# A change to a kernel

A Trainium2 kernel in Tile for eight cores. Each change is traced through the code before it is run; then its result is given, and at the end why.

## The inputs

From the reference program:

~~~python
kernel_name = 'mk_sandwich_d2_jaxref_r8_893c63'
~~~

The reference program's inputs, by name, type and shape, before any split over the cores:

~~~text
L0_attn_x: bfloat16 [4, 512, 256]
L0_attn_A_log: bfloat16 [256, 16]
L0_attn_D: bfloat16 [256]
L0_attn_W_xproj: bfloat16 [96, 256]
L0_attn_W_dt: bfloat16 [256, 64]
L0_attn_b_dt: bfloat16 [256]
L0_ffn_gamma: bfloat16 [256]
L0_ffn_beta: bfloat16 [256]
L0_ffn_weight: bfloat16 [256, 256]
L0_ffn_bias: bfloat16 [256]
L0_ffn_alpha: bfloat16 [256]
L1_attn_W_delta: bfloat16 [256, 128]
L1_attn_W_dt: bfloat16 [128, 256]
L1_attn_b_dt: bfloat16 [256]
L1_attn_W_B: bfloat16 [256, 16]
L1_attn_W_C: bfloat16 [256, 16]
L1_attn_A_log: bfloat16 [256, 16]
L1_attn_D: bfloat16 [256]
L1_ffn_gate_w: bfloat16 [16, 256]
L1_ffn_w1: bfloat16 [16, 176, 256]
L1_ffn_w2: bfloat16 [16, 256, 176]
L1_ffn_w3: bfloat16 [16, 176, 256]
L1_ffn_sw1: bfloat16 [352, 256]
L1_ffn_sw2: bfloat16 [256, 352]
L1_ffn_sw3: bfloat16 [352, 256]
~~~

## The kernel

This version passes the check below.

~~~python
from concourse import mybir
from concourse import replica_groups as rg
from concourse.masks import make_identity
F32 = mybir.dt.float32
BF = mybir.dt.bfloat16
I32 = mybir.dt.int32
HF = mybir.dt.float16
AF = mybir.ActivationFunctionType
ALU = mybir.AluOpType
ET = mybir.EngineType
EPS = 1e-5
NG = 8
SEG = 130
def input_shard_spec():
    return {}
def kernel(tc, ins, outs):
    nc = tc.nc
    V, S, P, T = nc.vector, nc.scalar, nc.gpsimd, nc.tensor
    out = outs[0]
    with (
        tc.sbuf_pool(name="const", bufs=1) as cst,
        tc.sbuf_pool(name="work", bufs=2) as wk,
        tc.psum_pool(name="big", bufs=2) as pbig,
        tc.psum_pool(name="misc", bufs=2) as pmisc,
        tc.psum_pool(name="acc", bufs=2) as pacc,
        tc.manual_schedule(),
    ):
        st_in = [[cst.tile([128, 32], HF, name=f"sti{l}{c}") for c in range(2)] for l in range(2)]
        st_out = [[cst.tile([128, 32], HF, name=f"sto{l}{c}") for c in range(2)] for l in range(2)]
        og = cst.tile([128, 8, 2, 256], BF, name="og")
        WG = [cst.tile([128, 8, 768], BF, name=f"wg{s}") for s in range(3)]
        shared = [st_in[l][c][:] for l in range(2) for c in range(2)] + [og[:]] + [w[:] for w in WG]
        xs2 = cst.tile([128, 2, 256], BF, name="xs2")
        xs = [xs2[:, c, :] for c in range(2)]
        w1n = cst.tile([128, 3, 256], BF, name="w1n")
        w3n = cst.tile([128, 3, 256], BF, name="w3n")
        w2n = cst.tile([128, 2, 384], BF, name="w2n")
        def arms(engines):
            for arm in tc.SwitchCoreId(engines, n=128):
                yield arm.logical, arm.logical % 8, arm.node_id_4
        S.preload_act_table_set("natural_log_exp_and_others")
        x_in = ins["L0_attn_x"]
        for _, r, _n in arms([ET.SP]):
            b, q = r // 2, r % 2
            nc.sync.dma_start(
                out=xs2[:], in_=x_in[b].rearrange("(c q p) d -> q p c d", c=2, q=2)[q]
            )
        def load(shape, src, name, dt=BF):
            t = cst.tile(shape, dt, name=name)
            nc.sync.dma_start(out=t[:], in_=src)
            return t
        def brow(src, name):
            return load([128, 256], src[:].unsqueeze(0).broadcast_to([128, 256]), name)
        wx = load([96, 256], ins["L0_attn_W_xproj"][:, :], "wx")
        wdt0 = load([128, 2, 64], ins["L0_attn_W_dt"][:, :].rearrange("(k p) r -> p k r", p=128), "wdt0")
        al0 = load([128, 2, 16], ins["L0_attn_A_log"][:, :].rearrange("(k p) n -> p k n", p=128), "al0")
        bd0 = load([1, 256], ins["L0_attn_b_dt"][:].unsqueeze(0), "bd0")
        al1 = load([128, 2, 16], ins["L1_attn_A_log"][:, :].rearrange("(k p) n -> p k n", p=128), "al1")
        D0 = brow(ins["L0_attn_D"], "D0")
        fw = load([128, 2, 256], ins["L0_ffn_weight"][:, :].rearrange("(k p) i -> p k i", p=128), "fw")
        gbr = cst.tile([4, 128], BF, name="gbr")
        nc.sync.dma_start(out=gbr[0:2, :], in_=ins["L0_ffn_gamma"][:].rearrange("(k p) -> k p", p=128))
        nc.sync.dma_start(out=gbr[2:4, :], in_=ins["L0_ffn_beta"][:].rearrange("(k p) -> k p", p=128))
        fbias = load([1, 256], ins["L0_ffn_bias"][:].unsqueeze(0), "fbias")
        alpha = brow(ins["L0_ffn_alpha"], "alpha")
        w1f = ins["L1_ffn_w1"][:, :, :].rearrange("e i d -> (e i) d")
        w3f = ins["L1_ffn_w3"][:, :, :].rearrange("e i d -> (e i) d")
        w2, sw1, sw2, sw3 = ins["L1_ffn_w2"], ins["L1_ffn_sw1"], ins["L1_ffn_sw2"], ins["L1_ffn_sw3"]
        for _, r, _n in arms([ET.SP]):
            j0 = r * 384
            nr = min(384, 2816 - j0)
            ns = nr // 128
            nc.sync.dma_start(out=w1n[:, 0:ns, :], in_=w1f[j0:j0 + nr, :].rearrange("(s p) d -> p s d", p=128))
            nc.sync.dma_start(out=w3n[:, 0:ns, :], in_=w3f[j0:j0 + nr, :].rearrange("(s p) d -> p s d", p=128))
            j = j0
            while j < j0 + nr:
                e = j // 176
                je = min((e + 1) * 176, j0 + nr)
                nc.sync.dma_start(
                    out=w2n[:, :, j - j0:je - j0],
                    in_=w2[e, :, j - e * 176:je - e * 176].rearrange("(k p) i -> p k i", p=128),
                )
                j = je
            if ns < 3:
                ms = (3 - ns) * 128
                nc.sync.dma_start(out=w1n[:, ns:3, :], in_=sw1[0:ms, :].rearrange("(s p) d -> p s d", p=128))
                nc.sync.dma_start(out=w3n[:, ns:3, :], in_=sw3[0:ms, :].rearrange("(s p) d -> p s d", p=128))
                nc.sync.dma_start(out=w2n[:, :, nr:384], in_=sw2[:, 0:ms].rearrange("(k p) i -> p k i", p=128))
        wdel = load([128, 2, 128], ins["L1_attn_W_delta"][:, :].rearrange("(k p) r -> p k r", p=128), "wdel")
        wdt1 = load([128, 256], ins["L1_attn_W_dt"][:, :], "wdt1")
        bd1 = load([1, 256], ins["L1_attn_b_dt"][:].unsqueeze(0), "bd1")
        wbc = cst.tile([128, 2, 32], BF, name="wbc")
        nc.sync.dma_start(out=wbc[:, :, 0:16], in_=ins["L1_attn_W_B"][:, :].rearrange("(k p) n -> p k n", p=128))
        nc.sync.dma_start(out=wbc[:, :, 16:32], in_=ins["L1_attn_W_C"][:, :].rearrange("(k p) n -> p k n", p=128))
        D1 = brow(ins["L1_attn_D"], "D1")
        gw = load([16, 256], ins["L1_ffn_gate_w"][:, :], "gw")
        s1n = load([96, 256], sw1[256:352, :], "s1n")
        s3n = load([96, 256], sw3[256:352, :], "s3n")
        s2n = load([128, 2, 96], sw2[:, 256:352].rearrange("(k p) i -> p k i", p=128), "s2n")
        idf = cst.tile([128, 128], F32, name="idf")
        idh = cst.tile([128, 128], HF, name="idh")
        idb = cst.tile([128, 128], BF, name="idb")
        epst = cst.tile([128, 2], F32, name="epst")
        P.memset(epst[:, 0:1], EPS)
        P.memset(epst[:, 1:2], EPS * EPS)
        make_identity(nc, idb[:])
        P.tensor_copy(idh[:], idb[:])
        P.tensor_copy(idf[:], idb[:])
        ones = cst.tile([1, 128], BF, name="ones")
        P.memset(ones[:], 1.0)
        zrow = cst.tile([1, 256], BF, name="zrow")
        P.memset(zrow[:], 0.0)
        NAA = 5
        aas = [cst.tile([128, NG, SEG], F32, name=f"aa{i}") for i in range(NAA)]
        bbs = [cst.tile([128, NG, SEG], HF, name=f"bb{i}") for i in range(NAA)]
        for i in range(NAA):
            P.memset(aas[i][:, :, 0:2], 0.0)
            P.memset(bbs[i][:, :, 0:1], 0.0)
        for l in range(2):
            for c in range(2):
                P.memset(st_in[l][c][:], 0.0)
        def mps(shape, dt=F32):
            return pmisc.tile(shape, dt, name="mps")
        with tc.collective(replica_groups=[list(range(8))], shared_outs=shared, sems=21) as cc:
            sst = {}
            si = 0
            for l in range(2):
                for c in range(2):
                    for g in range(4):
                        sst[l, c, g] = cc.sems[si]
                        si += 1
            s_out = cc.sems[si:si + 4]
            s_w = cc.sems[si + 4]
            for _, r, _n in arms([ET.Pool]):
                for l in range(2):
                    for c in range(2):
                        for g4 in range(4):
                            if r % 2 == 1 or c == 1:
                                cc.wait_inc(sst[l, c, g4], 16, acquire=[st_in[l][c][:, g4 * 8:(g4 + 1) * 8]])
            selE = cst.tile([16, 16, 176], HF, name="selE")
            def rstd_of(var_ap, scale=1.0, eps=0):
                r = wk.tile([128, 1], F32, name="rstd", bufs=8)
                S.activation(r[:], var_ap, AF.Ln, bias=epst[:, eps:eps + 1], scale=scale)
                S.activation(r[:], r[:], AF.Exp, scale=-0.5)
                return r
            def rstd_dve(var_ap):
                k = 0.703952253
                a = wk.tile([128, 1], F32, name="hv", bufs=4)
                b = wk.tile([128, 1], F32, name="hb", bufs=4)
                t = wk.tile([128, 1], F32, name="nt", bufs=4)
                r = wk.tile([128, 1], F32, name="rstd", bufs=8)
                V.tensor_scalar(a[:], var_ap, EPS, 1.0 / (k * k), ALU.add, ALU.mult)
                V.tensor_scalar(b[:], var_ap, EPS, 0.5, ALU.add, ALU.mult)
                V.tensor_scalar(r[:].bitcast(I32), a[:].bitcast(I32), -0.5, float(0x5F1FFFF9), ALU.mult, ALU.add)
                V.scalar_tensor_tensor(t[:], r[:], a[:], r[:], ALU.mult, ALU.mult)
                V.scalar_tensor_tensor(r[:], t[:], 2.38924456, r[:], ALU.subtract, ALU.mult)
                V.scalar_tensor_tensor(t[:], r[:], b[:], r[:], ALU.mult, ALU.mult)
                V.scalar_tensor_tensor(r[:], t[:], 1.5, r[:], ALU.subtract, ALU.mult)
                return r
            def stats(src):
                st = wk.tile([128, 6], F32, name="st", bufs=8)
                mv = wk.tile([128, 2], F32, name="mv", bufs=8)
                V.bn_stats(st[:], src)
                V.bn_aggr(mv[:], st[:])
                return mv
            def transposed(src16, name):
                ps = mps([128, 2, 128], HF)
                for k in range(2):
                    T.transpose(ps[:, k, :], src16[:, k * 128:(k + 1) * 128], idh[:])
                xT = wk.tile([128, 2, 128], HF, name=name, bufs=4)
                S.copy(xT[:], ps[:])
                return xT
            def neg_exp(al, name):
                a = cst.tile([128, 32], F32, name=name)
                S.activation(a[:], al[:].rearrange("p k n -> p (k n)"), AF.Exp)
                return a
            dg = [cst.tile([128, 32, 128], HF, name=f"dg{l}") for l in range(2)]
            wxT = cst.tile([128, 2, 96], BF, name="wxT")
            wdT0 = cst.tile([64, 256], BF, name="wdT0")
            pres = {}
            scr = [[nc.dram_tensor(f"scr{l}{c}", [24, 128], HF) for c in range(2)] for l in range(2)]
            done = 0
            def attn_pre(l, c, x):
                mv = stats(x)
                rs = rstd_of(mv[:, 1:2])
                yield (1.45, 0.65) if l else (0.5, 0.9)
                xh = wk.tile([128, 256], HF, name="xh")
                V.tensor_scalar(xh[:], x, mv[:, 0:1], rs[:], ALU.subtract, ALU.mult)
                xT = transposed(xh, "xT")
                if l == 0:
                    yield (0.2, 1.2)
                    ps = mps([96, 128])
                    for k in range(2):
                        T.matmul(ps[:], wxT[:, k, :], xT[:, k, :], start=(k == 0), stop=(k == 1))
                    pj = wk.tile([96, 128], HF, name="pj")
                    S.copy(pj[:], ps[:])
                    dtp, bc, base, rows = pj[0:64, :], pj[64:96, :], 64, pj[72:96, :]
                else:
                    ps = mps([128, 128])
                    for k in range(2):
                        T.matmul(ps[:], wdel[:, k, :], xT[:, k, :], start=(k == 0), stop=(k == 1))
                    dpt = wk.tile([128, 128], HF, name="dpt")
                    S.copy(dpt[:], ps[:])
                    ps2 = mps([32, 128])
                    for k in range(2):
                        T.matmul(ps2[:], wbc[:, k, :], xT[:, k, :], start=(k == 0), stop=(k == 1))
                    bct = wk.tile([32, 128], HF, name="bct")
                    S.copy(bct[:], ps2[:])
                    dtp, bc, base, rows = dpt[:], bct[:], 0, bct[8:32, :]
                if l == 0:
                    yield (0.5, 0.0)
                BC = [wk.tile([128, 16, 128], HF, name=f"bc{i}") for i in range(2)]
                first = l == 0 and c == 0
                if not first:
                    nc.sync.dma_start(out=scr[l][c][:, :], in_=rows[:])
                    nc.sync.dma_start(
                        out=BC[0][:, 8:16, :], in_=scr[l][c][0:8, :].unsqueeze(0).broadcast_to([128, 8, 128])
                    )
                    nc.sync.dma_start(
                        out=BC[1][:], in_=scr[l][c][8:24, :].unsqueeze(0).broadcast_to([128, 16, 128])
                    )
                wdT = wdT0 if l == 0 else wdt1
                bd = bd0 if l == 0 else bd1
                ps = mps([128, 2, 128])
                for k in range(2):
                    T.matmul(ps[:, k, :], bd[:, k * 128:(k + 1) * 128], ones[:], start=True, stop=False)
                    T.matmul(ps[:, k, :], wdT[:, k * 128:(k + 1) * 128], dtp, start=False, stop=True)
                e = wk.tile([128, 2, 128], F32, name="sp")
                S.activation(e[:], ps[:], AF.Abs)
                S.activation(e[:], e[:], AF.Exp, scale=-1.0)
                S.activation(e[:], e[:], AF.Ln, bias=1.0)
                def bcast(i, g):
                    pb = pbig.tile([128, NG, 128], F32, name="pb")
                    for n in range(NG):
                        row = base + i * 16 + g * NG + n
                        T.matmul(
                            pb[:, n, :], idh[base:base + 32, row:row + 1].broadcast_to([32, 128]), bc,
                            start=True, stop=True,
                        )
                    S.copy(BC[i][:, g * NG:(g + 1) * NG, :], pb[:])
                bcast(0, 0)
                yield (0.33, 4.3) if l else (0.0, 2.6)
                dt = wk.tile([128, 2, 128], HF, name="dt")
                V.scalar_tensor_tensor(dt[:], ps[:], 0.0, e[:], ALU.max, ALU.add)
                u = wk.tile([128, 2, 128], HF, name="u")
                V.tensor_tensor(u[:], dt[:], xT[:], ALU.mult)
                pres[l, c] = p = dict(dt=dt, u=u, B=BC[0], C=BC[1])
                p["ready"] = 1
                yield (0.5, 0.5)
                p["ready"] = 4
                if first:
                    bcast(0, 1)
                    yield (0.0, 0.0)
                    bcast(1, 0)
                    p["c0"] = True
                    yield (0.0, 0.5)
                    bcast(1, 1)
                p["c0"] = p["c"] = True
                yield (0.0, 2.0)
                xn = wk.tile([128, 256], F32, name="xn")
                P.tensor_scalar(xn[:], x, mv[:, 0:1], rs[:], ALU.subtract, ALU.mult)
                dx = wk.tile([128, 256], F32, name="dx")
                P.tensor_tensor(dx[:], xn[:], (D0, D1)[l][:], ALU.mult)
                p["dx"] = dx
            yps = {}
            STG = [(0, 0), (0, 1), (1, 0), (1, 1)]
            def can_prep(i):
                p = pres.get(STG[i // 4])
                return p is not None and p.get("ready", 0) > min(i % 2, 1)
            def prep(i):
                prep_a(i)
                if i != 15:
                    prep_b(i)
            def prep_b(i):
                p = pres[STG[i // 4]]
                k, g = divmod(i % 4, 2)
                bb = bbs[i % NAA]
                (V if i in (0, 1, 4, 8, 12) else P).tensor_tensor(
                    bb[:, :, 2:SEG],
                    p["u"][:, k, :].unsqueeze(1).broadcast_to([128, NG, 128]),
                    p["B"][:, g * NG:(g + 1) * NG, :],
                    ALU.mult,
                )
            def prep_a(i):
                l, c = STG[i // 4]
                p = pres[l, c]
                k, g = divmod(i % 4, 2)
                aa = aas[i % NAA]
                pd = pbig.tile([128, NG, 128], F32, name="pb")
                step = NG if i % 4 else NG // 2
                for n0 in range(0, NG, step):
                    for n in range(n0, n0 + step):
                        T.matmul(pd[:, n, :], dg[l][:, (i % 4) * NG + n, :], p["dt"][:, k, :], start=True, stop=True)
                    S.activation(aa[:, n0:n0 + step, 2:SEG], pd[:, n0:n0 + step, :], AF.Exp)
            def state_in(i):
                l, c = STG[i // 4]
                V.tensor_copy(
                    bbs[i % NAA][:, :, 1:2], st_in[l][c][:, (i % 4) * 8:(i % 4 + 1) * 8].unsqueeze(2)
                )
            def scan(i, h, hh, parts=2):
                l, c = STG[i // 4]
                if i % 4 == 0 and h == 0:
                    yps[l, c] = yp = pacc.tile([128, 256], F32, name="yp")
                    T.matmul(yp[:], zrow[:, 0:128], zrow[:], start=True, stop=False, skip_group_check=True)
                aa, bb = aas[i % NAA], bbs[i % NAA]
                w = slice(h * NG // parts, (h + 1) * NG // parts)
                V.tensor_tensor_scan(
                    hh[:, w, :].rearrange("p n t -> p (n t)"),
                    aa[:, w, :].rearrange("p n t -> p (n t)"),
                    bb[:, w, :].rearrange("p n t -> p (n t)"),
                    0.0, ALU.mult, ALU.add,
                )
            def state_out(i, hh):
                l, c = STG[i // 4]
                w = slice(i % 4 * 8, i % 4 * 8 + 8)
                so = st_out[l][c]
                V.tensor_copy(so[:, w].unsqueeze(2), hh[:, :, SEG - 1:SEG])
                for lg, r, node in arms([ET.Pool]):
                    dc = c if r % 2 == 0 else 1
                    if r % 2 == 0 or c == 0:
                        pi = rg.get_cc_xor_peer_info(lg, 1, node_id_4=node)
                        cc.remote_dma(
                            st_in[l][dc][:, w], so[:, w],
                            remote_sem=sst[l, dc, i % 4], pid=pi.peer_pid,
                            routing_id=pi.peer_routing_id, dma_engine_mask=pi.peer_dma_mask,
                        )
            def readout(i, hh):
                l, c = STG[i // 4]
                k, g = divmod(i % 4, 2)
                yp = yps[l, c]
                hc = wk.tile([128, NG, 128], HF, name="hc", bufs=3)
                (P if i in (2, 10) else V).tensor_tensor(hc[:], hh[:, :, 2:SEG], pres[l, c]["C"][:, g * NG:(g + 1) * NG, :], ALU.mult)
                late.append((i, yp, k, hc))
                if i % 4 == 3 and i != 11:
                    accumulate()
            late = []
            def finish_scans():
                l, c = STG[3]
                hh = wk.tile([128, NG, SEG], HF, name="hh", bufs=3)
                hc = wk.tile([128, NG, 128], HF, name="hc", bufs=3)
                for h in range(2):
                    scan(15, h, hh)
                    w = slice(h * NG // 2, (h + 1) * NG // 2)
                    V.tensor_tensor(
                        hc[:, w, :], hh[:, w, 2:SEG], pres[l, c]["C"][:, NG + h * NG // 2:NG + (h + 1) * NG // 2, :],
                        ALU.mult,
                    )
                    for n in range(h * NG // 2, (h + 1) * NG // 2):
                        T.matmul(
                            yps[l, c][:, 128:256], hc[:, n, :], idh[:], start=False,
                            stop=(n == NG - 1), skip_group_check=True,
                        )
                    if h:
                        state_out(15, hh)
            def accumulate():
                while late:
                    accumulate_one(*late.pop(0))
            def accumulate_one(i, yp, k, hc):
                for n in range(NG):
                    T.matmul(
                        yp[:, k * 128:(k + 1) * 128], hc[:, n, :], idh[:], start=False,
                        stop=(i % 4 == 3 and n == NG - 1), skip_group_check=True,
                    )
            def yout(l, c):
                y = wk.tile([128, 256], F32, name="y")
                V.tensor_tensor(y[:], yps[l, c][:], pres[l, c]["dx"][:], ALU.add)
                return y
            def residual(x, y_ap, name, res, outap=None, rstd=rstd_of):
                mv = stats(y_ap)
                rs = rstd(mv[:, 1:2])
                yield (1.0, 0.65) if rstd is rstd_of else (1.9, 0.0)
                t = wk.tile([128, 256], F32, name="rt")
                V.tensor_scalar(t[:], y_ap, mv[:, 0:1], rs[:], ALU.subtract, ALU.mult)
                if outap is None:
                    xo = wk.tile([128, 256], F32, name=name, bufs=1)
                    V.tensor_tensor(xo[:], t[:], x, ALU.add)
                    res[name] = xo[:]
                else:
                    V.tensor_tensor(outap, t[:], x, ALU.add)
            X = {}
            def ffn(c):
                y = yout(0, c)
                yield from residual(xs[c], y[:], f"x1_{c}", X)
                x = X[f"x1_{c}"]
                mv = stats(x)
                rs = rstd_of(mv[:, 1:2], scale=1.0 + EPS, eps=1)
                yield 1.45, 0.65
                z = wk.tile([128, 256], F32, name="z")
                V.tensor_scalar(z[:], x, mv[:, 0:1], rs[:], ALU.subtract, ALU.mult)
                ps = mps([128, 2, 128])
                for k in range(2):
                    T.transpose(ps[:, k, :], z[:, k * 128:(k + 1) * 128], idf[:])
                aT = wk.tile([128, 2, 128], BF, name="aT")
                for k in range(2):
                    S.activation(aT[:, k, :], ps[:, k, :], AF.Sign, scale=gbf[:, k:k + 1], bias=gbf[:, 2 + k:3 + k])
                fp = mps([128, 256])
                T.matmul(fp[:], ones[:], fbias[:], start=True, stop=False)
                T.matmul(fp[:], aT[:, 0, :], fwT[:, 0, :], start=False, stop=False)
                T.matmul(fp[:], aT[:, 1, :], fwT[:, 1, :], start=False, stop=True)
                yield 0.33, 2.4
                f = wk.tile([128, 256], F32, name="f")
                V.tensor_tensor(f[:], fp[:], alpha[:], ALU.mult)
                yield from residual(x, f[:], f"x2_{c}", X)
                yield from attn_pre(1, c, X[f"x2_{c}"])
            prog = {}
            def moe(c):
                last = c == 1
                rstd = rstd_dve if last else rstd_of
                y = yout(1, c)
                yield from residual(X[f"x2_{c}"], y[:], f"x3_{c}", X, rstd=rstd)
                x = X[f"x3_{c}"]
                mv = stats(x)
                rs = rstd(mv[:, 1:2])
                yield (2.4, 0.0) if last else (1.1, 0.9)
                while done < 16:
                    yield 0.0, 0.3
                if not last:
                    S.preload_act_table_set("silu_and_others")
                xh = wk.tile([128, 256], HF, name="xh")
                V.tensor_scalar(xh[:], x, mv[:, 0:1], rs[:], ALU.subtract, ALU.mult)
                xT = transposed(xh, "xT")
                yield 0.2, 1.6
                gp = mps([128, 16])
                for k in range(2):
                    T.matmul(gp[:], xT[:, k, :], gwT[:, k, :], start=(k == 0), stop=(k == 1))
                order = [r * 3 + s for s in range(3) for r in range(8)] + [24]
                groups = [order[i:i + 4] for i in range(0, 25, 4)]
                acc = pacc.tile([128, 256], F32, name="yp")
                wr = wk.tile([128, 24, 128], BF, name="wr", bufs=2)
                pend = {}
                lag = 1 if last else 2
                def up(gi):
                    gr = groups[gi]
                    nb = len(gr)
                    R = 96 if gr[0] == 24 else 128
                    pab = pbig.tile([128, 2, 4, 128], F32, name="pb")
                    for i, j in enumerate(gr):
                        for m in range(2):
                            for k in range(2):
                                if j < 24:
                                    o = m * 256 + k * 128
                                    lh = WG[j % 3][:, j // 3, o:o + 128]
                                else:
                                    lh = sT[:, m, k, :]
                                T.matmul(pab[0:R, m, i, :], lh, xT[:, k, :], start=(k == 0), stop=(k == 1))
                    sl = wk.tile([128, 4, 128], BF, name="sl", bufs=3)
                    S.activation(sl[0:R, 0:nb, :], pab[0:R, 0, 0:nb, :], AF.Silu)
                    hp = wk.tile([128, 4, 128], BF, name="hp", bufs=5)
                    S.copy(hp[0:R, 0:nb, :], pab[0:R, 1, 0:nb, :])
                    pend[gi] = sl, hp
                def mid(gi):
                    gr = groups[gi]
                    nb = len(gr)
                    R = 96 if gr[0] == 24 else 128
                    sl, hp = pend[gi]
                    (V if last else P).tensor_tensor(hp[0:R, 0:nb, :], sl[0:R, 0:nb, :], hp[0:R, 0:nb, :], ALU.mult)
                    pend[gi] = hp
                def gate(gi):
                    js = [j for j in groups[gi] if j < 22]
                    if js:
                        pw = mps([128, 4, 128])
                        for i, j in enumerate(js):
                            T.matmul(pw[:, i, :], sE[:, j * 128:(j + 1) * 128], wT[:], start=True, stop=True)
                        S.copy(wr[:, gi * 4:gi * 4 + len(js), :], pw[:, 0:len(js), :])
                def weigh(gi):
                    nr = sum(j < 22 for j in groups[gi])
                    hw = None
                    if nr:
                        hw = wk.tile([128, 4, 128], BF, name="hw", bufs=4)
                        (V if last or gi > 2 else P).tensor_tensor(
                            hw[:, 0:nr, :], pend[gi][:, 0:nr, :], wr[:, gi * 4:gi * 4 + nr, :], ALU.mult
                        )
                    pend[gi] = pend[gi], hw
                nd = [0]
                def down(gi):
                    hp, hw = pend.pop(gi)
                    for i, j in enumerate(groups[gi]):
                        if j < 24:
                            src = hw if j < 22 else hp
                            lh, rh = src[:, i, :], WG[j % 3][:, j // 3, 512:768]
                        else:
                            lh, rh = hp[0:96, i, :], s2T[:]
                        T.matmul(acc[:], lh, rh, start=(nd[0] == 0), stop=(nd[0] == 24))
                        nd[0] += 1
                m8 = wk.tile([128, 8], F32, name="m8")
                V.max(m8[:], gp[:])
                nm = wk.tile([128, 1], F32, name="nm")
                V.tensor_scalar(nm[:], m8[:, 0:1], -0.5, None, ALU.mult)
                th = wk.tile([128, 16], F32, name="th")
                S.activation(th[:], gp[:], AF.Tanh, bias=nm[:], scale=0.5)
                up(0)
                yield 0.4, 1.0
                ex = wk.tile([128, 16], F32, name="ex")
                den = wk.tile([128, 16], F32, name="den")
                sm = wk.tile([128, 1], F32, name="sm")
                V.tensor_scalar(den[:], th[:], -1.0, 1.0, ALU.mult, ALU.add)
                V.reciprocal(den[:], den[:])
                mk = wk.tile([128, 16], F32, name="mk")
                V.tensor_scalar(mk[:], gp[:], m8[:, 1:2], None, ALU.is_ge)
                V.scalar_tensor_tensor(ex[:], th[:], 1.0, den[:], ALU.add, ALU.mult, accum_out=sm[:])
                V.reciprocal(sm[:], sm[:])
                w = wk.tile([128, 16], HF, name="w")
                V.scalar_tensor_tensor(w[:], ex[:], sm[:], mk[:], ALU.mult, ALU.mult)
                ps = mps([16, 128], HF)
                T.transpose(ps[:], w[:], idh[:])
                wT = wk.tile([16, 128], HF, name="wT")
                S.copy(wT[:], ps[:])
                sE = selE[:].rearrange("e a b -> e (a b)")
                gate(0)
                up(1)
                yield 0.6, 0.8
                for g in range(7):
                    mid(g)
                    if g < 6:
                        gate(g + 1)
                    if g + 2 < 7:
                        up(g + 2)
                    if g == 6 and last:
                        S.preload_act_table_set("natural_log_exp_and_others")
                    if last:
                        weigh(g)
                    elif g:
                        weigh(g - 1)
                    if g >= lag:
                        down(g - lag)
                    prog[c] = g
                    yield 0.95 * last, 1.3 + 0.7 * (not last)
                if not last:
                    weigh(6)
                for g in range(7 - lag, 7):
                    down(g)
                yield 0.0, 1.0
                yield from residual(
                    x, acc[:], None, X, outap=og[:, 0, c, :], rstd=rstd_of if last else rstd_dve
                )
                for lg, r, node in arms([ET.Pool]):
                    if r:
                        pi = rg.get_cc_xor_peer_info(lg, r, node_id_4=node)
                        cc.remote_dma(
                            og[:, r, c, :], og[:, 0, c, :], remote_sem=s_out[c * 2 + r % 2], pid=pi.peer_pid,
                            routing_id=pi.peer_routing_id, dma_engine_mask=pi.peer_dma_mask,
                        )
                    else:
                        for q in range(2):
                            tot = sum(
                                bin(rg.get_cc_xor_peer_info(lg ^ o, o, node_id_4=node).peer_dma_mask).count("1")
                                for o in range(1, 8) if o % 2 == q
                            )
                            ranks = slice(2, 8, 2) if q == 0 else slice(1, 8, 2)
                            cc.wait_inc(s_out[c * 2 + q], tot, acquire=[og[:, ranks, c, :]])
                ov = out[:, :, :].rearrange("b (c q p) d -> c q p b d", c=2, q=2)
                iv = og[:].rearrange("p (b q) c d -> c q p b d", q=2)
                for _lg, r, _node in arms([ET.SP]):
                    if r == 0:
                        for q in range(2):
                            nc.sync.dma_start(out=ov[c, q], in_=iv[c, q])
            gbf = cst.tile([128, 4], F32, name="gbf")
            fwT = cst.tile([128, 2, 256], BF, name="fwT")
            gwT = cst.tile([128, 2, 16], BF, name="gwT")
            sT = cst.tile([128, 2, 2, 96], BF, name="sT")
            s2T = cst.tile([96, 256], BF, name="s2T")
            wmy = [cst.tile([128, 768], BF, name=f"wmy{s}") for s in range(3)]
            def ffn_weights():
                ps = mps([128, 4], BF)
                T.transpose(ps[:], gbr[:], idb[0:4, 0:4])
                S.copy(gbf[:], ps[:])
                yield 0.0, 0.5
                sgs = []
                for k in range(2):
                    mv = stats(fw[:, k, :])
                    nmu = wk.tile([128, 1], F32, name="nmu")
                    V.tensor_scalar(nmu[:], mv[:, 0:1], -1.0, None, ALU.mult)
                    sg = wk.tile([128, 256], BF, name="sg")
                    S.activation(sg[:], fw[:, k, :], AF.Sign, bias=nmu[:])
                    sgs.append(sg)
                yield 1.5, 1.0
                for k in range(2):
                    ps = mps([128, 2, 128], BF)
                    for i in range(2):
                        T.transpose(ps[:, i, :], sgs[k][:, i * 128:(i + 1) * 128], idb[:])
                    S.copy(fwT[:, :, k * 128:(k + 1) * 128], ps[:])
                    yield 0.0, 1.0
            wtot = [0]
            def moe_weights(s):
                ps = mps([128, 768], BF)
                for k in range(2):
                    T.transpose(ps[:, k * 128:(k + 1) * 128], w1n[:, s, k * 128:(k + 1) * 128], idb[:])
                    T.transpose(ps[:, 256 + k * 128:256 + (k + 1) * 128], w3n[:, s, k * 128:(k + 1) * 128], idb[:])
                    T.transpose(ps[:, 512 + k * 128:512 + (k + 1) * 128], w2n[:, k, s * 128:(s + 1) * 128], idb[:])
                S.copy(wmy[s][:], ps[:])
            def moe_send(piece):
                s, f = divmod(piece, 3)
                f = slice(f * 256, f * 256 + 256)
                wtot[0] += cc.remote_dma_broadcast_einops(
                    WG[s][:, :, f], wmy[s][:, f], remote_sem=s_w, repeat="R p f -> S p R f"
                )
                if piece == 8:
                    cc.wait_inc(s_w, wtot[0], acquire=[w[:] for w in WG])
            def shared_weights():
                ps = mps([128, 2, 16], BF)
                for k in range(2):
                    T.transpose(ps[:, k, :], gw[:, k * 128:(k + 1) * 128], idb[0:16, 0:16])
                S.copy(gwT[:], ps[:])
                yield 0.0, 3.0
                ps = mps([128, 2, 2, 96], BF)
                for m, sn in enumerate((s1n, s3n)):
                    for k in range(2):
                        T.transpose(ps[:, m, k, :], sn[:, k * 128:(k + 1) * 128], idb[0:96, 0:96])
                S.copy(sT[:], ps[:])
                yield 0.0, 3.0
                ps = mps([96, 256], BF)
                for k in range(2):
                    T.transpose(ps[:, k * 128:(k + 1) * 128], s2n[:, k, :], idb[:])
                S.copy(s2T[:], ps[:])
            ps = mps([128, 2, 96], BF)
            for k in range(2):
                T.transpose(ps[:, k, :], wx[:, k * 128:(k + 1) * 128], idb[0:96, 0:96])
            p0 = attn_pre(0, 0, xs[0])
            p1 = attn_pre(0, 1, xs[1])
            next(p0)
            V.tensor_copy(wxT[:], ps[:])
            ps = mps([64, 256], BF)
            for k in range(2):
                T.transpose(ps[:, k * 128:(k + 1) * 128], wdt0[:, k, :], idb[:])
            next(p0)
            V.tensor_copy(wdT0[:], ps[:])
            A0 = neg_exp(al0, "A0")
            for n in range(8):
                V.tensor_scalar(dg[0][:, n, :], idh[:], A0[:, n:n + 1], -1.0, ALU.mult, ALU.mult)
            next(p0)
            P.tensor_copy(selE[:], idh[0:16, 0:16].unsqueeze(2).broadcast_to([16, 16, 176]))
            P.tensor_scalar(A0[:], A0[:], -1.0, 1.0, ALU.mult, ALU.mult)
            def dgs(l, g, A):
                P.tensor_tensor(
                    dg[l][:, g * 8:(g + 1) * 8, :],
                    idh[:].unsqueeze(1).broadcast_to([128, 8, 128]),
                    A[:, g * 8:(g + 1) * 8].unsqueeze(2).broadcast_to([128, 8, 128]),
                    ALU.mult,
                )
            for g in range(1, 4):
                dgs(0, g, A0)
            next(p0)
            next(p1)
            next(p0)
            prep(0)
            next(p0)
            prep_a(1)
            done = 2
            next(p0)
            A1 = cst.tile([128, 32], F32, name="A1")
            def later():
                yield 0.0, 5.0
                S.activation(A1[:], al1[:].rearrange("p k n -> p (k n)"), AF.Exp)
                P.tensor_scalar(A1[:], A1[:], -1.0, 1.0, ALU.mult, ALU.mult)
                yield 0.0, 1.0
                yield from ffn_weights()
                yield from shared_weights()
                for g in range(4):
                    dgs(1, g, A1)
                    yield 0.0, 2.5
            clk = [0.0]
            class Side:
                def __init__(self, gen):
                    self.gen, self.at, self.over = gen, clk[0], False
                def step(self):
                    clk[0] = max(clk[0], self.at)
                    got = next(self.gen, None)
                    if got is None:
                        self.over = True
                    else:
                        clk[0] += got[0]
                        self.at = clk[0] + got[1]
            sides = [Side(p0), Side(p1), Side(later())]
            todo = [lambda: Side(ffn(0)), lambda: Side(ffn(1)), lambda: Side(moe(0))]
            def more(upto):
                nonlocal done
                while done < min(16, upto) and can_prep(done):
                    prep(done)
                    done += 1
            def gap():
                moved = True
                while moved:
                    moved = False
                    for one in sides:
                        if not one.over and one.at <= clk[0]:
                            one.step()
                            moved = True
                            break
            def force():
                live = [one for one in sides if not one.over]
                min(live, key=lambda one: one.at).step()
            for i in range(16):
                ahead = i + (2 if i < 12 else 3)
                while done <= i:
                    force()
                    more(i + 1)
                if i >= 4 and i % 4 == 0:
                    while "dx" not in pres[STG[i // 4 - 1]]:
                        force()
                    sides.insert(0, todo[i // 4 - 1]())
                    sides[0].at = clk[0] + 0.5
                if i == 12:
                    accumulate()
                if i == 4:
                    sides[0].step()
                if i % 4 == 0:
                    state_in(i)
                if i == 15:
                    accumulate()
                    finish_scans()
                    break
                if i == 12:
                    while not can_prep(13):
                        sides[1].step()
                    more(16)
                if i == 13:
                    prep_b(15)
                hh = wk.tile([128, NG, SEG], HF, name="hh", bufs=3)
                parts = 4 if 4 <= i < 12 else 2
                for h in range(parts // 2):
                    if h:
                        gap()
                    scan(i, h, hh, parts)
                    clk[0] += 2.4 / parts
                if i == 1:
                    readout(0, hh0)
                if i > 3:
                    if i != 12:
                        gap()
                    more(ahead)
                for h in range(parts // 2, parts):
                    if h > parts // 2:
                        gap()
                    scan(i, h, hh, parts)
                    if h < parts - 1:
                        clk[0] += 2.4 / parts
                if i % 4 != 3:
                    accumulate()
                state_out(i, hh)
                if 2 <= i < 11:
                    moe_send(i - 2)
                clk[0] += 1.4
                gap()
                more(ahead)
                if i == 0:
                    prep_b(1)
                    hh0 = hh
                    state_in(1)
                    gap()
                    more(3)
                    continue
                while "c" not in pres[STG[i // 4]] and not (i % 2 == 0 and "c0" in pres[STG[i // 4]]):
                    force()
                if i % 4 < 3:
                    state_in(i + 1)
                readout(i, hh)
                clk[0] += 0.6
                gap()
                more(ahead + 1)
                if 1 <= i < 4:
                    moe_weights(i - 1)
            m0, m1 = sides[0], Side(moe(1))
            def m0_to(g):
                while prog.get(0, -1) < g:
                    m0.step()
            sides.insert(0, m1)
            m0_to(3)
            m1.step()
            m1.step()
            m0_to(4)
            m1.step()
            m0_to(5)
            m1.step()
            m0_to(6)
            m1.step()
            m0.step()
            while not all(one.over for one in sides):
                force()
~~~

## The check

Each version is built for the chip and then run in the instruction-level simulator with its race detector on. The run must end, and the outputs must be finite and agree with the reference within bounds. A version can fail by a data race, a semaphore race, a deadlock, NaN or inf, wrong values, a read of memory that it has not written, or a refusal by the build. The simulator fills memory that was never written with NaN and refuses most reads of bytes that still belong to an earlier tile. Tile gives a tile its slot at its first write; tiles of one tag take their slots in the order in which the code first writes them, while other ready work may be reordered; a deadlock over slots is found when the kernel is built. The race detector takes semaphore waits and drains, with what follows from them, as order. Queue order serves between TensorE's matmuls and transposes, except in the row-tile case below; on another engine it does not order a compute instruction's write after an earlier compute instruction's read, whatever the distance. It also counts as data races, when nothing orders them, two engines on one PSUM bank and 32-partition quadrant, reads included; two matmuls from different row tiles of one tiling mode into one bank and quadrant; and two Pool instructions in which different Q7 cores both read or both write the same 16 partitions, the cores being counted from each operand's start partition. A wait on an engine's compute instruction covers its earlier compute instructions. Most reads of SBUF or PSUM bytes last written under another tensor's name are refused, padding included.

## Change 1, to the kernel above

~~~diff
--- before.py
+++ after.py
@@ -716,7 +716,7 @@
                 if i == 13:
                     prep_b(15)
                 hh = wk.tile([128, NG, SEG], HF, name="hh", bufs=3)
-                parts = 4 if 4 <= i < 12 else 2
+                parts = 4 if 4 < i < 12 and i != 8 else 2
                 for h in range(parts // 2):
                     if h:
                         gap()
@@ -725,7 +725,7 @@
                 if i == 1:
                     readout(0, hh0)
                 if i > 3:
-                    if i != 12:
+                    if i not in (4, 12):
                         gap()
                     more(ahead)
                 for h in range(parts // 2, parts):
~~~

### Trace

1. Hunk 1 changes `parts` at i=4 and i=8 from 4 to 2. It alters the scan slices of `aa`, `bb` and `hh` on VectorE and the `clk` steps. Hunk 2 drops the middle `gap()` at i=4. It touches emission order only, and through that the tags "mps" (2 slots), "pb" (2), "rstd", "st", "mv" and "yp".

2. Scan slices: `w = slice(h * NG // parts, (h + 1) * NG // parts)` gives 0:4 and 4:8 with parts=2, where 4 gave 0:2, 2:4, 4:6 and 6:8. Does a longer scan carry state across groups? Each group begins with `P.memset(aas[i][:, :, 0:2], 0.0)` and `P.memset(bbs[i][:, :, 0:1], 0.0)`, so column 0 has a=0, b=0 and resets the state. Column 1 has a=0 and b=state. The values are therefore identical, and i=0..3 already use two halves.

3. Loop coverage: with parts=2, `range(1)` runs h=0 and `range(1, 2)` runs h=1. Both halves of `hh` are written before `state_out` and `readout`. At h=1, `h > parts // 2` is false and `h < parts - 1` is false, so `clk` gains 1.2 at i=4 and i=8. Formerly it gained 3 × 0.6 = 1.8. Gaps lost: at i=8 the two inner ones, and at i=4 those two plus the middle one.

4. Could fewer gaps starve a producer? `more(ahead)` at i=4 wants `done` up to 6, and `can_prep` protects it. If tiles are missing, `while done <= i: force(); more(i + 1)` emits them before iteration 5. At i=8, stage (1,0) must have `ready`; the same loop forces it. `while "c" not in pres[...]` forces C, and "dx" is forced at the next stage start. No dictionary key is read early.

5. Emission at i=4: ffn(0) is inserted with `at = clk + 0.5`, then `sides[0].step()` runs `yout(0,0)`, stats and `rstd_of`, adding 1.0 to `clk` and setting `at = clk + 0.65`. The first half adds 1.2. Formerly the middle gap at +1.2 could emit the next ffn step. Now it waits for the gap after `state_out`, at +1.2+1.4, so the residual and the second `rstd_of` move behind the second half. Only the order on each queue moves; Tile derives the waits.

6. Can the new order make a slot cycle on "mps"? Tiles held over a yield are `fp` in ffn (yield 0.33, 2.4) and `ps` in `attn_pre` (yields 0.33, 4.3 or 0.0, 2.6). A cycle needs two later "mps" tiles written before the held tile's reader is emitted. Other "mps" writers during i=4..8 are `later()` (`ffn_weights`, `shared_weights`). `moe_weights` runs only for i=1..3.

7. ffn(0) runs through z, `ps`, `aT` and `fp`, with `fp` held for 2.4. `later()` begins at about 5.0 and takes steps at +1.0, +0.5, +1.0, +1.0, +1.0, then +3.0 and +3.0. In i=0..3 each iteration adds at least 1.2+1.4+0.6 = 3.2, about 12.8 before i=4 plus the side costs, so `ffn_weights` is likely finished or nearly so. The three tiles of `shared_weights` are 3.0 apart.

8. While `fp` is held 2.4, the spacing of 3.0 admits one `later` tile when gaps are regular. A gap loop sets `at = clk + got[1]` on emission, so one gap can emit each generator once for a positive delay, except where `V` costs advance `clk`. One tile of `later` beside `fp` fills slot two without a cycle. Two would need `fp` unread over two `later` steps, at least 3.0 apart; `sides` lists ffn first, so once `fp`'s reader is due it goes ahead of `later`.

9. Is `gbf` or `fwT` read before it is written? ffn(0) needs `gbf` and `fwT` from `ffn_weights`. The change only delays ffn(0) against `later`, so this order becomes safer.

10. The attn_pre(1,0) `ps` is held for 4.3, and `dg[1]` comes from `dgs(1, g, A1)` in `later`. Those four steps use no "mps". If `shared_weights` still had steps during that hold, one "mps" would fit; it started near 10 to 13, so it ends well before. At i=8, ffn(1) enters with the `attn_pre` of chunk 0 already past `dt`, since `prep(8)` requires `ready`. ffn(1)'s own "mps" users are sequential.

11. Could prep(8) read `dg[1]` before `dgs` writes it? `later` must finish group 0 before `prep_a(8)`, and the `prep_a` of stages 9 to 11 need groups 1 to 3. A later ffn chain delays `prep(8)` relative to `later`. At i=8 fewer gaps emit fewer side steps, but `dgs` is due by about 30 on the clock, near i=7 or 8.

12. PSUM "yp": `yps[0,0]` is read by `yout` at i=4, after `accumulate()` at i=3. `yps[0,1]` is first written by `scan(4, 0)`, and `yps[1,0]` reuses slot 0 at i=8, after that reader. `state_out` still follows the full scan, and the semaphore waits are untouched.

13. The forecast is a pass. The riskiest access is the moved "mps" use around `fp` and `ps`. The line that limits it is `if not one.over and one.at <= clk[0]` with ffn first in `sides`. The exact clock sequence was not fully summed, which leaves some risk of a slot cycle.

Verdict before the run: it passes the check (chance of passing: 77 in 100).

### Result

The version read memory that it had not written, or went out of bounds.

~~~text
concourse.bass_interp.WorkerFailure: Worker process crashed during simulation: 7 (exit code 1)
Worker 7 raised RuntimeError: Attempt to read data for sbuf tensor fwT_2556 (id: 63) accessed memory that's partially uninitialized
~~~

## Trying a fix

Worker 7 read `fwT` with part of it unwritten. Step 9 has the direction wrong. `later()` writes columns 0:128 of `fwT`, then 128:256 one side step afterwards. At i=4 `ffn(0)` is due at 17.05 and `later` at 15.9. Formerly the dropped h=1 gap at 17.0 wrote the first half, and the middle gap the second, at 19.05. Now both wait for 19.0: `ffn(0)` goes first and is next due at 21.1; `later` writes the first half and is next due at 21.45. At i=5 the h=1 gap at 21.65 takes `ffn(0)` first, so its matmuls read `fwT[:, 0, :]` half written. The second half must be emitted before those matmuls. Waiting inside `ffn` for a flag holds for any gap pattern and restores none. By the same count, `dg[1]`, `gwT`, `sT` and `s2T` stay ahead of their readers.

~~~diff
--- before.py
+++ after.py
@@ -386,4 +386,6 @@
                 rs = rstd_of(mv[:, 1:2], scale=1.0 + EPS, eps=1)
                 yield 1.45, 0.65
+                while prog.get("fw") != 1:
+                    yield 0.0, 0.3
                 z = wk.tile([128, 256], F32, name="z")
                 V.tensor_scalar(z[:], x, mv[:, 0:1], rs[:], ALU.subtract, ALU.mult)
@@ -580,4 +582,5 @@
                         T.transpose(ps[:, i, :], sgs[k][:, i * 128:(i + 1) * 128], idb[:])
                     S.copy(fwT[:, :, k * 128:(k + 1) * 128], ps[:])
+                    prog["fw"] = k
                     yield 0.0, 1.0
             wtot = [0]
~~~

At 21.65 `ffn(0)` yields until 21.95, `later` writes the second half in the same gap, and the middle gap of i=5 emits the matmuls. No PSUM tile is held across the wait. `fp` then shares "mps" with only the `gwT` transpose. `dgs` group 0 comes near 29.4, `prep(8)` near 36; group 3 comes in i=8, before `prep(11)` in i=9. What remains is a slot cycle or race that the first fault hid. Chance of passing: 88 in 100.

The patched version passed the check.

The run confirms that, with the wait, the version passes; it does not test the clock sums, and the patched version was not run on a chip. The patch cures the fault: both copies are emitted before the matmuls, and both parts of the change stay. It gives up one early emission slot of `ffn(0)`: by the count, the `fwT` matmuls are emitted at 22.25 on `clk`, not at 21.65. `dg[1]`, written by `dgs(1, g, A1)`, still reaches `prep_a` by clock order alone and could take a like guard.

## Why change 1 failed

Tile derives a wait from writes already traced, so a read emitted before its write gets none. `later()` and `ffn` are Python generators, and `clk`, the order of `sides` and the forced steps alone decide which is emitted first. Before the change, the extra gaps at i=4 protected these lines, not a guard. On a chip the matmul would use whatever bytes lie there, since no wait makes it follow the later copy.

The trace in hindsight. Step 9 went wrong: "The change only delays ffn(0) against `later`, so this order becomes safer." It assumed that lost gaps hold back only ffn. A gap steps every due side, `later()` included, and `sides.insert(0, ...)` puts ffn first, so with fewer gaps ffn wins when both are due. Step 8 noted that priority and used it only for slots.

Step 7 rested on "likely finished or nearly so" without summing `clk`. The failing version had no guard tying the `fwT` matmuls to `ffn_weights`, unlike `can_prep` or the "dx" loop, which should have forced the sum; the patched version adds one. Step 7 also gave the i=0..3 iterations about 3.2 each, but i=0 leaves by `continue` before its 0.6, so the total is 12.2 before side costs. Its conclusion was false: both `fwT` copies were still to come when ffn(0) entered at i=4. Step 10's "it started near 10 to 13" for `shared_weights` fails with it, because `shared_weights` follows the second copy.

Step 4's "No dictionary key is read early" covered Python keys, not tiles. Step 5's "Only the order on each queue moves; Tile derives the waits" missed that a read emitted ahead of its write gets no wait. Step 8's spacing of 3.0 rested on step 7's guess: with `ffn_weights` unfinished, its "mps" steps can come 1.0 apart. Step 13 therefore named the wrong access as the riskiest. Step 11's "due by about 30" holds only for group 0 of `dgs`; by the count, group 3 comes only near 38, in i=8. Step 6's list of tiles held over a yield leaves out `gp` in `moe`, which `mk` reads after a yield.

To carry over. When a change moves emission points in a kernel that orders generators by a modelled clock, list each tile written in one generator and read in another, and require a guard or a full clock sum that puts the write first in emission order.
